# A change to a kernel

A Trainium2 kernel in raw Bass. Each change is traced through the code before it is run; then its result is given, and at the end why.

## The inputs

From the reference program:

~~~python
kernel_name = 'mk_conv_preact_d2_conv_nchw256_7bfb95'
~~~

The reference program's inputs, by name, type and shape:

~~~text
x: float32 [4, 256, 64, 64]
L0_conv_gamma: float32 [256]
L0_conv_beta: float32 [256]
L0_conv_w_qkv: float32 [384, 256]
L0_conv_w_out: float32 [256, 128]
L0_conv_b_out: float32 [256]
L1_conv_w_off: float32 [18, 256, 3, 3]
L1_conv_b_off: float32 [18]
L1_conv_w: float32 [256, 256, 3, 3]
L1_conv_b: float32 [256]
L1_conv_gn_w: float32 [256]
L1_conv_gn_b: float32 [256]
~~~

## The kernel

This version passes the check below. Parts that the changes do not touch are left out, as marked.

~~~python
import concourse.bass as bass
from concourse import mybir
from contextlib import ExitStack
F32 = mybir.dt.float32
F16 = mybir.dt.float16
I32 = mybir.dt.int32
U32 = mybir.dt.uint32
RMAX = bass.bass_isa.ReduceOp.max
ACT = mybir.ActivationFunctionType
ALU = mybir.AluOpType
AX = mybir.AxisListType
B, C, H, W = 4, 256, 64, 64
P = 128
CC = C // P
N = H * W
NC = 512
CHUNKS = N // NC
HEADS, DH = 4, 32
HID = HEADS * DH
SCALE = DH ** -0.5
JT = N // P
K, TAPS = 3, 9
HP, WP = H + 2, W + 2
EPS = 1e-5
GROUP = C // 32
TILES = N // P
LEAD = WP + 1
PTILES = HP * WP // P
PGROUPS = [4] * (PTILES // 4) + [PTILES % 4]
OFFS = 2 * TAPS
CT = NC // P
SUBS = 2
STEPS = SUBS * TAPS
ST = CT // SUBS
MAX_UNITS = CT * HEADS * CHUNKS
LIFT = 2.0 ** 11
ONE = 2.0 ** 15
ROWS = 3 * DH + 3
RING = 3
SUMG = 2
NCORN = 6
NEG_AT = JT - HEADS
SLOTS = STEPS + 2
FROM = 2
SLOT_OF = {FROM + v * (JT - 2 - FROM) // SLOTS: v for v in range(SLOTS)}
def max_plan(conv):
    plan, left = [0] * JT, MAX_UNITS
    for jt in range(FROM, NEG_AT):
        plan[jt] = min(left, (5 if jt in SLOT_OF else 5) if conv else 5)
        left -= plan[jt]
    assert left == 0
    return plan
def build(nc, x, gamma, beta, wqkvT, woutT, bout, woffT, boff, wcT, bconv, gnw, gnb,
          ident_c, gmean_c, all_c, base_c, out):
    xv = x.rearrange("b (cc p) h w -> b p cc (h w)", p=P)
    ov = out.rearrange("b (cc p) h w -> b p cc (h w)", p=P)
    qkp = nc.dram_tensor("qk_parts", (2, 2, HID, N), F16).ap()
    x1s = nc.dram_tensor("x1_scratch", (B, P, CC, N), F32).ap()
    ys = nc.dram_tensor("y_scratch", (P, CC, N), F32).ap()
    tab = nc.dram_tensor("corner_table", (LEAD + HP * WP, 4 * C), F32).ap()
    ctx = ExitStack()
    with ctx:
        def sb(name, shape, dt=F32):
            return ctx.enter_context(nc.sbuf_tensor(name, shape, dt))
        ident = sb("ident", [P, P])
        identh = sb("identh", [P, P], F16)
        gmean = sb("gmean", [P, P])
        allmean = sb("allmean", [P, P])
        ones = sb("ones", [P, DH])
        base = sb("base", [P, TILES, OFFS])
        wqkv = sb("wqkv", [P, CC, 3 * HID])
        wout = sb("wout", [P, C])
        woff = sb("woff", [P, CC * TAPS, DH])
        wc = sb("wc", [P, CC * TAPS, C])
        vecs = sb("vecs", [P, 6, CC])
        v_gamma, v_beta, v_bout, v_bconv, v_gnw, v_gnb = (vecs[:, i, :] for i in range(6))
        v_boff = sb("v_boff", [P, 1])
        kk = sb("kk", [P, HP * WP * CC * 2], F16)
        kst = kk[:, 0:HEADS * N].rearrange("p (h j) -> p h j", h=HEADS)
        qkf = kk[:, 0:2 * 2 * N].bitcast(F32).rearrange("p (w n) -> p w n", w=2)
        h1 = kk[:, :].bitcast(F32).rearrange("p (cc y x) -> p cc y x", cc=CC, x=WP)
# ... lines 82 to 84 left out
        quarter = [wide[:, i * HEADS * NC:(i + 1) * HEADS * NC] for i in range(4)]
        vsb = sb("vsb", [P, JT, HID])
        qn = sb("qn", [P, HEADS, NC], F16)
        qc = sb("qc", [P, HEADS, NC], F16)
        pflat = [sb(f"probs{i}", [P, HEADS * NC])[:, :] for i in range(2)] + [quarter[0]]
        probs = [t.rearrange("p (h n) -> p h n", h=HEADS) for t in pflat]
        psums = [t.rearrange("p (h n) -> p h n", h=HEADS) for t in quarter[1:3]]
        parts = [sb(f"parts{i}", [P, 2, NC], F16) for i in range(4)]
# ... lines 93 to 122 left out
        ps = ctx.enter_context(nc.psum_tensor("ps", [P, 8, NC], F32))
        banks = [ps[:, i, :] for i in range(8)]
        S, MX = banks[0:2], banks[2:4]
        PV, SUM, VT, Y = banks[4:8]
        WIDE = [ps[:, 2 * i:2 * i + 2, :].rearrange("p b n -> p (b n)") for i in range(3)]
        VB = banks[6:8]
        sems = []
        def sem(name):
            s = ctx.enter_context(nc.semaphore(name))
            sems.append(s)
            return s
# ... lines 134 to 147 left out
        mx_full, mx_read, neg_ready = sem("mx_full"), sem("mx_read"), sem("neg_ready")
        s_full, exp_done, p_used = (sem(n) for n in ("s_full", "exp_done", "p_used"))
        attn_ready, proj_full, x1_ready = sem("attn_ready"), sem("proj_full"), sem("x1_ready")
        idx_ready, w_ready, blend_chain = sem("idx_ready"), sem("w_ready"), sem("blend_chain")
        sum_used, offT_read = sem("sum_used"), sem("offT_read")
        gathered = [sem(f"gathered{i}") for i in range(NCORN)]
        p_added, first_corner = sem("p_added"), sem("first_corner")
        blended, vt_full, vt_sb, conv_done, y_ready = (
            sem(n) for n in ("blended", "vt_full", "vt_sb", "conv_done", "y_ready"))
# ... lines 157 to 161 left out
        def clear():
            nc.gpsimd.dma_reset(range(gathered[0].num, gathered[-1].num + 1))
            nc.gpsimd.sem_clear(range(sems[0].num, sems[-1].num + 1))
            nc.all_engine_barrier()
        def linker(dve):
            n = [0]
            def link(ins):
                n[0] += 1
                ins.then_inc(chain, 1)
                dve.wait_ge(chain, n[0])
            return link
        def dve_moments(link, stats):
            for c in range(CC):
                link(nc.vector.bn_aggr(mv[:, c, :], stats[:, c, :, :].rearrange("p a s -> p (a s)")))
            link(nc.vector.tensor_tensor(mom[:, 1, :], mv[:, :, 0], mv[:, :, 0], ALU.mult))
            link(nc.vector.tensor_tensor(mom[:, 1, :], mom[:, 1, :], mv[:, :, 1], ALU.add))
            nc.vector.tensor_copy(mom[:, 0, :], mv[:, :, 0]).then_inc(mom_ready, 1)
        def pe_group_means(pe, n):
            pe.wait_ge(mom_ready, n)
            nc.tensor.matmul(VT[:, 0:2 * CC], gmean[:, :], mom[:, :, :].rearrange("p s c -> p (s c)"),
                             start=True, stop=True).then_inc(grp_ready, 1)
        def act_root(act, n):
            act.wait_ge(root_in, n)
            nc.scalar.activation(sm[:, 1, :], sm[:, 0, :], ACT.Sqrt).then_inc(root_out, 1)
        def dve_rsqrt(dve, link, out_ap, n):
            dve.wait_ge(root_out, n)
            link(nc.vector.reciprocal(sm[:, 2, :], sm[:, 1, :]))
            link(nc.vector.tensor_tensor(sm[:, 3, :], sm[:, 2, :], sm[:, 2, :], ALU.mult))
            link(nc.vector.tensor_tensor(sm[:, 3, :], sm[:, 3, :], sm[:, 0, :], ALU.mult))
            link(nc.vector.tensor_scalar(sm[:, 3, :], sm[:, 3, :], -0.5, 1.5, ALU.mult, ALU.add))
            link(nc.vector.tensor_tensor(out_ap, sm[:, 3, :], sm[:, 2, :], ALU.mult))
        def dve_group_var(dve, link, n):
            dve.wait_ge(grp_ready, n)
            link(nc.vector.tensor_copy(gm[:, :, :].rearrange("p s c -> p (s c)"), VT[:, 0:2 * CC]))
            link(nc.vector.tensor_tensor(sm[:, 4, :], gm[:, 0, :], gm[:, 0, :], ALU.mult))
            link(nc.vector.tensor_tensor(sm[:, 5, :], gm[:, 1, :], sm[:, 4, :], ALU.subtract))
            nc.vector.tensor_scalar(sm[:, 0, :], sm[:, 5, :], EPS, None, ALU.add).then_inc(root_in, 1)
        def dve_affine(link, dst, rate, weight, bias, done):
            if weight is not None:
                link(nc.vector.tensor_tensor(dst[:, 0, :], rate, weight, ALU.mult))
            link(nc.vector.tensor_tensor(sm[:, 7, :], gm[:, 0, :], dst[:, 0, :], ALU.mult))
            if bias is None:
                nc.vector.tensor_scalar(dst[:, 1, :], sm[:, 7, :], -1.0, None, ALU.mult).then_inc(done, 1)
            else:
                nc.vector.tensor_tensor(dst[:, 1, :], bias, sm[:, 7, :], ALU.subtract).then_inc(done, 1)
        with nc.Block() as block:
            @block.sync
            def _(sp):
                loads = [(ident[:, :], ident_c), (gmean[:, :], gmean_c), (allmean[:, :], all_c),
                         (base[:, :, :], base_c), (wqkv[:, :, :], wqkvT), (wout[:, :], woutT),
                         (wc[:, :, :], wcT)]
                loads += [(vecs[:, i, :], v) for i, v in enumerate((gamma, beta, bout, bconv, gnw, gnb))]
                for dst, src in loads:
                    sp.dma_start(dst, src).then_inc(loaded, 16)
                sp.wait_ge(ones_set, 3)
                sp.dma_start(woff[:, :, 0:OFFS], woffT).then_inc(loaded, 16)
                for t in range(4):
                    sp.dma_start(v_boff[DH * t:DH * t + OFFS, :], boff).then_inc(loaded, 16)
                n = 16 * (len(loads) + 5)
                sp.wait_ge(ring_zero, 1)
                rows = LEAD + HP * WP - PTILES * P
                sp.dma_start(tab[PTILES * P:LEAD + HP * WP, :], corners[0][0:rows, :]).then_inc(stored[0], 16)
                sp.dma_start(tab[0:LEAD, :], corners[0][0:LEAD, :]).then_inc(stored[0], 16)
                sp.wait_ge(stored[0], 32)
                sp.wait_ge(loaded, n)
            @block.gpsimd
            def _(pool):
                nc.gpsimd.memset(ones[:, :], 1.0).then_inc(ones_set, 1)
                nc.gpsimd.memset(woff[:, :, :], 0.0).then_inc(ones_set, 1)
                nc.gpsimd.memset(v_boff[:, :], 0.0).then_inc(ones_set, 1)
                nc.gpsimd.memset(corners[0][:, :], 0.0).then_inc(ring_zero, 1)
            @block.vector
            def _(dve):
                dve.wait_ge(loaded, 16 * 18)
                nc.vector.tensor_copy(identh[:, :], ident[:, :]).then_inc(chain, 1)
        clear()
        def load_q(sp, n):
            cols = bass.ds(n * NC, NC)
            for r, part in enumerate((0, 0, 1)):
                sp.dma_start(qn[DH * r:DH * (r + 1), :, :],
                             qkp[0, part, :, cols].rearrange("(h c) j -> c h j", h=HEADS)).then_inc(q_loaded, 16)
        def pe_max(pe, u, MX=MX):
            t, h, j = u // (HEADS * CHUNKS), u // CHUNKS % HEADS, u % CHUNKS
            if u >= len(MX):
                pe.wait_ge(mx_read, u - len(MX) + 1)
            nc.tensor.matmul(MX[u % len(MX)], qn[0:3 * DH, h, t * P:(t + 1) * P], kst[0:3 * DH, h, j * NC:(j + 1) * NC],
                             start=True, stop=True).then_inc(mx_full, 1)
        def dve_max(dve, u, MX=MX):
            dve.wait_ge(mx_full, u + 1)
            nc.vector.reduce_max(mx[:, u // CHUNKS, u % CHUNKS:u % CHUNKS + 1], MX[u % len(MX)],
                                 AX.X).then_inc(mx_read, 1)
        def dve_neg(dve, link, units, per_row):
            dve.wait_ge(mx_read, units)
            link(nc.vector.reduce_max(neg[:, :], mx[:, :, 0:per_row], AX.X))
            link(nc.vector.tensor_scalar(neg[:, :], neg[:, :], -1.0 / ONE, None, ALU.mult))
            link(nc.vector.tensor_copy(negp[:, :, 0], neg[:, :]))
            link(nc.vector.tensor_tensor(neg2[:, :], neg[:, :], negp[:, :, 0], ALU.subtract))
            link(nc.vector.tensor_copy(negp[:, :, 1], neg2[:, :]))
            nc.vector.tensor_tensor(negp[:, :, 2], neg2[:, :], negp[:, :, 1], ALU.subtract).then_inc(neg_ready, 1)
        def pe_neg(pe, h, units):
            if h == 0:
                pe.wait_ge(neg_ready, 1)
            if h >= 2:
                pe.wait_ge(mx_read, units + h - 1)
            for t in range(CT):
                ins = nc.tensor.matmul(MX[h % 2][3 * DH:ROWS, t * P:(t + 1) * P], negp[:, t * HEADS + h, :],
                                       identh[:, :], start=True, stop=True, tile_position=(0, 3 * DH))
            ins.then_inc(mx_full, 1)
        def dve_neg_rows(dve, h, units):
            dve.wait_ge(mx_full, units + h + 1)
            nc.vector.tensor_copy(qn[3 * DH:ROWS, h, :], MX[h % 2][3 * DH:ROWS, :]).then_inc(mx_read, 1)
        def dve_take_q(dve):
            nc.vector.tensor_copy(qc[0:ROWS, :, :], qn[0:ROWS, :, :])
        PAIRS = CHUNKS // 2
        PUNITS = CT * HEADS * PAIRS
        VUNITS = JT // 4
        def first_max(b, fb):
            with nc.Block() as block:
                @block.sync
                def _(sp):
                    if fb is not None:
                        finish_loads(sp, fb)
                @block.tensor
                def _(pe):
                    if fb is not None:
                        pe_group_means(pe, 1)
                    if b is not None:
                        for u in range(PUNITS):
                            th, j = divmod(u, PAIRS)
                            t, h = divmod(th, HEADS)
                            if u >= 3:
                                pe.wait_ge(mx_read, u - 2)
                            for i in range(2):
                                cols = slice((2 * j + i) * NC, (2 * j + i + 1) * NC)
                                ins = nc.tensor.matmul(WIDE[u % 3][:, i * NC:(i + 1) * NC],
                                                       qn[0:3 * DH, h, t * P:(t + 1) * P], kst[0:3 * DH, h, cols],
                                                       start=True, stop=True)
                            ins.then_inc(mx_full, 1)
                        for h in range(HEADS):
                            pe_neg(pe, h, PUNITS)
                @block.scalar
                def _(act):
                    if fb is not None:
                        act_root(act, 1)
                        act.wait_ge(aff_ready, 1)
                        for i in range(CHUNKS):
                            finish_act(act, i)
                @block.vector
                def _(dve):
                    link = linker(dve)
                    if fb is not None:
                        dve_moments(link, st)
                        dve_group_var(dve, link, 1)
                        dve_rsqrt(dve, link, sm[:, 6, :], 1)
                        dve_affine(link, aff, sm[:, 6, :], v_gnw, v_gnb, aff_ready)
                    if b is not None:
                        for u in range(PUNITS):
                            dve.wait_ge(mx_full, u + 1)
                            nc.vector.reduce_max(mx[:, u // PAIRS, u % PAIRS:u % PAIRS + 1], WIDE[u % 3], AX.X)\
                                .then_inc(mx_read, 1)
                            if fb is not None and u % 8 == 7:
                                finish_dve(dve, u // 8)
                        dve_neg(dve, link, PUNITS, PAIRS)
                        for h in range(HEADS):
                            dve_neg_rows(dve, h, PUNITS)
                        dve.wait_ge(mx_read, PUNITS + HEADS)
                        dve_take_q(dve)
                    else:
                        for n in range(CHUNKS):
                            finish_dve(dve, n)
            clear()
        fbufs = [t.rearrange("p (a c n) -> p a c n", a=2, c=CC) for t in pflat[0:2]]
        def finish_loads(sp, b):
            def load(n):
                if n >= 2:
                    sp.wait_ge(stored[n % 2], 16 * (n // 2))
                cols = slice(n * NC, (n + 1) * NC)
                sp.dma_start(fbufs[n % 2][:, 0, :, :], ys[:, :, cols]).then_inc(in_loaded[n % 2], 16)
                sp.dma_start(fbufs[n % 2][:, 1, :, :], x1s[b, :, :, cols]).then_inc(in_loaded[n % 2], 16)
            load(0)
            for n in range(CHUNKS):
                if n + 1 < CHUNKS:
                    load(n + 1)
                sp.wait_ge(out_ready[n % 2], CC * (n // 2 + 1))
                sp.dma_start(ov[b, :, :, n * NC:(n + 1) * NC], fbufs[n % 2][:, 0, :, :]).then_inc(stored[n % 2], 16)
            for i in range(2):
                sp.wait_ge(stored[i], 16 * CHUNKS // 2)
        def finish_act(act, n):
            act.wait_ge(in_loaded[n % 2], 32 * (n // 2 + 1))
            for c in range(CC):
                nc.scalar.activation(fbufs[n % 2][:, 1, c, :], fbufs[n % 2][:, 1, c, :], ACT.Identity,
                                     bias=aff[:, 1, c:c + 1]).then_inc(norm_act, 1)
        def finish_dve(dve, n):
            dve.wait_ge(norm_act, CC * (n + 1))
            for c in range(CC):
                y = fbufs[n % 2][:, 0, c, :]
                nc.vector.scalar_tensor_tensor(y, y, aff[:, 0, c:c + 1], fbufs[n % 2][:, 1, c, :],
                                               ALU.mult, ALU.add).then_inc(out_ready[n % 2], 1)
        def chunk(b, ic, attn, prev, nxt, conv):
            plan = max_plan(conv) if nxt else [0] * JT
            slot = SLOT_OF if conv else {}
            mx_banks = MX if conv else MX + [VT, Y]
            with nc.Block() as block:
                @block.sync
                def _(sp):
                    if prev:
                        sp.dma_start(xr[:, :, :], xv[b, :, :, bass.ds(ic * NC - NC, NC)]).then_inc(loaded, 16)
                    if nxt:
                        load_q(sp, ic + 1)
                    if prev:
                        sp.wait_ge(x1_ready, CC)
                        sp.dma_start(x1s[b, :, :, bass.ds(ic * NC - NC, NC)], xr[:, :, :]).then_inc(stored[0], 16)
                    if conv:
                        for s in range(SUBS):
                            sp.wait_ge(y_ready, CC * (s + 1))
                            sp.dma_start(ys[:, :, bass.ds(ic * NC + s * ST * P, ST * P)], yc[s][:, :, :])\
                                .then_inc(stored[1], 16)
                    if prev:
                        sp.wait_ge(stored[0], 16)
                    if nxt:
                        sp.wait_ge(q_loaded, 16 * 3)
                    if conv:
                        sp.wait_ge(stored[1], 16 * SUBS)
                @block.gpsimd
                def _(pool):
                    if conv:
                        nc.gpsimd.tensor_copy(idxc[:, :], widx[:, :, :].rearrange("p t k -> p (t k)")
                                              [:, bass.ds(ic * CT * TAPS, CT * TAPS)]).then_inc(idx_ready, 1)
                        pool.wait_ge(idx_ready, 1)
                    def gather(s):
                        for i in range(ST):
                            u = s * ST + i
                            col = (s // TAPS * ST + i) * TAPS + s % TAPS
                            if u >= NCORN:
                                pool.wait_ge(blended, u - NCORN + 1)
                            nc.gpsimd.indirect_dma_start(
                                corners[u % NCORN][:, :], None, tab,
                                bass.IndirectOffsetOnAxis(ap=idxc[:, col:col + 1].bitcast(U32), axis=0))\
                                .then_inc(gathered[u % NCORN], 16)
                    ahead = NCORN // ST
                    if conv:
                        for s in range(ahead):
                            gather(s)
                    for jt in range(JT):
                        g, r = divmod(jt, SUMG)
                        if attn and r and jt < JT - SUMG:
                            n = g * (SUMG - 1) + r - 1
                            pool.wait_ge(exp_done, HEADS * (jt + 1))
                            if r == 1 and g >= 2:
                                pool.wait_ge(sum_used, g - 1)
                            if r > 1:
                                pool.wait_ge(p_added, n)
                            left = probs[(jt - 1) % RING] if r == 1 else psums[g % 2]
                            nc.gpsimd.tensor_tensor(psums[g % 2], left, probs[jt % RING], ALU.add).then_inc(p_added, 1)
                        v = slot.get(jt)
                        if v is not None and v + ahead < STEPS:
                            gather(v + ahead)
                    if conv:
                        for i in range(NCORN):
                            pool.wait_ge(gathered[i], 16 * (ST * STEPS // NCORN))
                @block.scalar
                def _(act):
                    if conv:
                        act.wait_ge(w_ready, 1)
                    def first(s):
                        if s >= 3:
                            act.wait_ge(vt_full, s - 2)
                        for i in range(ST):
                            u = s * ST + i
                            col = (s // TAPS * ST + i) * TAPS + s % TAPS
                            act.wait_ge(gathered[u % NCORN], 16 * (u // NCORN + 1))
                            nc.scalar.activation(vpix[s % 3][:, i, :], corners[u % NCORN][:, 0:C], ACT.Copy,
                                                 scale=wcur[:, 0, col:col + 1]).then_inc(first_corner, 1)
                    def evacuate(s):
                        act.wait_ge(vt_full, s + 1)
                        if s >= 2:
                            act.wait_ge(conv_done, s - 1)
                        nc.scalar.activation(vT[s % 2][:, :, :].rearrange("p c n -> p (c n)"), VT,
                                             ACT.Copy).then_inc(vt_sb, 1)
                    def finish(sub):
                        act.wait_ge(conv_done, TAPS * (sub + 1))
                        for o in range(CC):
                            nc.scalar.activation(yc[sub][:, o, :], Y[:, o * ST * P:(o + 1) * ST * P], ACT.Identity,
                                                 bias=v_bconv[:, o:o + 1]).then_inc(y_ready, 1)
                    for jt in range(JT):
                        v = slot.get(jt)
                        for h in range(HEADS):
                            if attn:
                                u = jt * HEADS + h
                                if h == 0 and jt >= RING:
                                    g, r = divmod(jt - RING, SUMG)
                                    act.wait_ge(p_used, jt - RING + 1)
                                    act.wait_ge(p_added, g * (SUMG - 1) + max(1, r))
                                act.wait_ge(s_full, u + 1)
                                nc.scalar.activation(probs[jt % RING][:, h, :], S[u % 2], ACT.Exp,
                                                     scale=escale[:, :]).then_inc(exp_done, 1)
                            if h == 1 and v is not None:
                                if v == 0:
                                    first(0)
                                if v + 1 < STEPS:
                                    first(v + 1)
                        if v is not None:
                            if 1 <= v <= STEPS:
                                evacuate(v - 1)
                            if v == TAPS + 1:
                                finish(0)
                        if conv and jt == JT - 1:
                            finish(1)
                    if attn:
                        act.wait_ge(sum_used, JT // SUMG + 1)
                        nc.scalar.activation(rsum[:, :], SUM, ACT.Copy).then_inc(attn_ready, 1)
                @block.vector
                def _(dve):
                    link = linker(dve)
                    if conv:
                        nc.vector.tensor_copy(wcur[:, :, :], wall[:, :, :, :].rearrange("p q t k -> p q (t k)")
                                              [:, :, bass.ds(ic * CT * TAPS, CT * TAPS)]).then_inc(w_ready, 1)
                        dve.wait_ge(w_ready, 1)
                    if prev:
                        link(nc.vector.reciprocal(rsum[:, :], rsum[:, :]))
                        nc.vector.tensor_tensor(an[:, :], an[:, :], rsum[:, :], ALU.mult).then_inc(norm_dve, 1)
                    def project():
                        dve.wait_ge(loaded, 16)
                        for o in range(CC):
                            dve.wait_ge(proj_full, o + 1)
                            nc.vector.scalar_tensor_tensor(xr[:, o, :], (VT, Y)[o], v_bout[:, o:o + 1], xr[:, o, :],
                                                           ALU.add, ALU.add).then_inc(x1_ready, 1)
                        for o in range(CC):
                            dve.wait_ge(x1_ready, o + 1)
                            nc.vector.bn_stats(st1[:, o, bass.ds(ic - 1, 1), :].rearrange("p a s -> p (a s)"),
                                               xr[:, o, :])
                    def y_stats(sub):
                        dve.wait_ge(y_ready, CC * (sub + 1))
                        for o in range(CC):
                            nc.vector.bn_stats(st[:, o, bass.ds(ic * SUBS + sub, 1), :].rearrange("p a s -> p (a s)"),
                                               yc[sub][:, o, :])
                    def blend(s, q):
                        for i in range(ST):
                            u = s * ST + i
                            col = (s // TAPS * ST + i) * TAPS + s % TAPS
                            v = vpix[s % 3][:, i, :]
                            if q == 1:
                                dve.wait_ge(gathered[u % NCORN], 16 * (u // NCORN + 1))
                                dve.wait_ge(first_corner, u + 1)
                            else:
                                dve.wait_ge(blend_chain, (s * 2 + q - 2) * ST + i + 1)
                            nc.vector.scalar_tensor_tensor(v, corners[u % NCORN][:, q * C:(q + 1) * C],
                                                           wcur[:, q, col:col + 1], v, ALU.mult, ALU.add)\
                                .then_inc(blended if q == 3 else blend_chain, 1)
                    unit = 0
                    for jt in range(JT):
                        v = slot.get(jt)
                        step = v if v is not None and v < STEPS else None
                        for n in range(max(plan[jt], 3)):
                            if n < plan[jt]:
                                dve_max(dve, unit, mx_banks)
                                unit += 1
                            if step is not None and n < 3:
                                blend(step, n + 1)
                        if prev and jt == FROM - 1:
                            project()
                        if v == TAPS + 2:
                            y_stats(0)
                        if conv and jt == JT - 1:
                            y_stats(1)
                        if nxt and jt == NEG_AT - 1:
                            dve_neg(dve, link, MAX_UNITS, CHUNKS)
                        if nxt and jt >= NEG_AT:
                            dve_neg_rows(dve, jt - NEG_AT, MAX_UNITS)
                    if nxt:
                        dve.wait_ge(mx_read, MAX_UNITS + HEADS)
                        dve.wait_ge(q_loaded, 16 * 3)
                        dve.wait_ge(s_full, JT * HEADS)
                        dve_take_q(dve)
                    if attn:
                        dve.wait_ge(p_used, JT)
                        nc.vector.tensor_copy(an[:, :], PV).then_inc(attn_ready, 1)
                @block.tensor
                def _(pe):
                    def turn(s):
                        pe.wait_ge(blended, ST * (s + 1))
                        if s:
                            pe.wait_ge(vt_sb, s)
                        elif prev:
                            pe.wait_ge(x1_ready, 1)
                        for c in range(CC):
                            for i in range(ST):
                                ins = nc.tensor.transpose(VT[:, (c * ST + i) * P:(c * ST + i + 1) * P],
                                                          vpix[s % 3][:, i, c * P:(c + 1) * P], ident[:, :])
                        ins.then_inc(vt_full, 1)
                    def convolve(s, c):
                        sub, tap = divmod(s, TAPS)
                        if c == 0:
                            pe.wait_ge(vt_sb, s + 1)
                            if tap == 0 and sub:
                                pe.wait_ge(y_ready, CC * sub)
                            if s == 0 and prev:
                                pe.wait_ge(x1_ready, CC)
                        for o in range(CC):
                            ins = nc.tensor.matmul(Y[:, o * ST * P:(o + 1) * ST * P],
                                                   wc[:, c * TAPS + tap, o * P:(o + 1) * P], vT[s % 2][:, c, :],
                                                   start=tap == 0 and c == 0 and o == 0,
                                                   stop=tap == TAPS - 1 and c == CC - 1, skip_group_check=True)
                        if c == CC - 1:
                            ins.then_inc(conv_done, 1)
                    def scores(jt, h):
                        u = jt * HEADS + h
                        if u >= 2:
                            pe.wait_ge(exp_done, u - 1)
                        nc.tensor.matmul(S[u % 2], kst[0:ROWS, h, jt * P:(jt + 1) * P], qc[0:ROWS, h, :], start=True,
                                         stop=True).then_inc(s_full, 1)
                    def weigh(jt):
                        pe.wait_ge(exp_done, HEADS * (jt + 1))
                        for h in range(HEADS):
                            band = slice(h * DH, (h + 1) * DH)
                            ins = nc.tensor.matmul(PV[band, :], vsb[:, jt, band], probs[jt % RING][:, h, :],
                                                   start=jt == 0, stop=jt == JT - 1, tile_position=(0, h * DH),
                                                   skip_group_check=True)
                        ins.then_inc(p_used, 1)
                    def sum_keys(added, start, stop):
                        for h in range(HEADS):
                            ins = nc.tensor.matmul(SUM[h * DH:(h + 1) * DH, :], ones[:, :], added[:, h, :],
                                                   start=start, stop=stop, tile_position=(0, h * DH),
                                                   skip_group_check=True)
                        ins.then_inc(sum_used, 1)
                    def add_up(g):
                        pe.wait_ge(p_added, (SUMG - 1) * (g + 1))
                        sum_keys(psums[g % 2], g == 0, False)
                    unit = 0
                    for jt in range(JT):
                        if nxt and jt == FROM:
                            pe.wait_ge(q_loaded, 16 * 3)
                            if prev and not conv:
                                pe.wait_ge(x1_ready, CC)
                        units = list(range(unit, unit + plan[jt]))
                        unit += plan[jt]
                        v = slot.get(jt)
                        def maxima(m=1):
                            for _ in range(m):
                                if units:
                                    pe_max(pe, units.pop(0), mx_banks)
                        if attn:
                            scores(jt, 0)
                        maxima()
                        if v is not None and v >= 2:
                            convolve(v - 2, 0)
                        if attn:
                            scores(jt, 1)
                        maxima()
                        if attn and jt:
                            weigh(jt - 1)
                        if len(units) > 2:
                            maxima()
                        if attn:
                            scores(jt, 2)
                        maxima(1)
                        if v is not None and 1 <= v <= STEPS:
                            turn(v - 1)
                        if attn and jt > SUMG and (jt - 1) % SUMG == 0:
                            add_up((jt - 1) // SUMG - 1)
                        if attn:
                            scores(jt, 3)
                        maxima()
                        if v is not None and v >= 2:
                            convolve(v - 2, 1)
                        maxima(len(units))
                        if prev and jt == FROM - 1:
                            pe.wait_ge(norm_dve, 1)
                            for o in range(CC):
                                nc.tensor.matmul((VT, Y)[o], wout[:, o * P:(o + 1) * P], an[:, :], start=True,
                                                 stop=True).then_inc(proj_full, 1)
                        if nxt and jt >= NEG_AT:
                            pe_neg(pe, jt - NEG_AT, MAX_UNITS)
                    if attn:
                        sum_keys(probs[(JT - 2) % RING], False, False)
                        weigh(JT - 1)
                        sum_keys(probs[(JT - 1) % RING], False, True)
            clear()
        def load_k(sp, h, units):
            for i in range(4):
                sp.wait_ge(stored[i], 16 * units // 4)
            for r, part in enumerate((0, 1, 0)):
                sp.dma_start(kst[DH * r:DH * (r + 1), h:h + 2, :],
                             qkp[1, part, h * DH:(h + 2) * DH, :].rearrange("(h c) j -> c h j", h=2))\
                    .then_inc(k_loaded, 16)
        def between(pb, b):
            pre = 1 if pb is not None else 0
            with nc.Block() as block:
                @block.sync
                def _(sp):
                    if pb is not None:
                        for c in range(CC):
                            sp.dma_start(xs[:, c, :], x1s[pb, :, c, :]).then_inc(loaded, 16)
                        sp.wait_ge(norm_act, 1)
                        sp.wait_ge(norm_dve, 1)
                    if b is not None:
                        for c in range(CC):
                            sp.dma_start(xs[:, c, :], xv[b, :, c, :]).then_inc(x_loaded, 16)
                    if pb is not None:
                        for g, m in enumerate(PGROUPS):
                            sp.wait_ge(px_act, g + 1)
                            sp.wait_ge(px_dve, min(g + 1, PTILES // 4))
                            for q in range(4):
                                first = LEAD + 4 * g * P - (q // 2 * WP + q % 2)
                                dst = tab[first:first + m * P, q * C:(q + 1) * C].rearrange("(t p) c -> p t c", p=P)
                                src = corners[g % 4][:, 0:m * C].rearrange("p (t c) -> p t c", t=m)
                                sp.dma_start(dst, src).then_inc(px_stored[g % 4], 16)
                    if b is not None:
                        for i in range(2 * CHUNKS):
                            which, n = 1 - i // CHUNKS, i % CHUNKS
                            sp.wait_ge(qk_lo, i + 1)
                            sp.dma_start(qkp[which, :, :, n * NC:(n + 1) * NC].rearrange("r p n -> p r n"),
                                         parts[i % 4][:, :, :]).then_inc(stored[i % 4], 16)
                            if i == CHUNKS - 1:
                                load_k(sp, 2, CHUNKS)
                        load_k(sp, 0, 2 * CHUNKS)
                        load_q(sp, 0)
                        sp.wait_ge(k_loaded, 16 * 6)
                        sp.wait_ge(q_loaded, 16 * 3)
                        sp.wait_ge(x_loaded, 16 * CC)
                    if pb is not None:
                        for i in range(4):
                            sp.wait_ge(px_stored[i], 64 * len(PGROUPS[i::4]))
                @block.gpsimd
                def _(pool):
                    if pb is not None:
                        for c in range(CC):
                            nc.gpsimd.memset(h1[:, c, 0, :], 0.0)
                            nc.gpsimd.memset(h1[:, c, HP - 1, :], 0.0)
                            nc.gpsimd.memset(h1[:, c, 1:HP - 1, 0:1], 0.0)
                            nc.gpsimd.memset(h1[:, c, 1:HP - 1, WP - 1:WP], 0.0).then_inc(ring_zero, 1)
                    if b is not None:
                        pool.wait_ge(amax_ready, 1)
                        nc.gpsimd.partition_all_reduce(pow2[:, :], amax2[:, :], P, RMAX).then_inc(amax_all, 1)
                        for h, units in ((2, CHUNKS), (0, 2 * CHUNKS)):
                            pool.wait_ge(qk_lo, units)
                            nc.gpsimd.memset(kst[3 * DH:ROWS, h:h + 2, :], ONE).then_inc(ones_set, 1)
                @block.scalar
                def _(act):
                    if pb is not None:
                        act_root(act, 1)
                        act.wait_ge(aff_ready, 1)
                        act.wait_ge(loaded, 16 * CC)
                        nc.scalar.activation(h1[:, 0, 1:H + 1, 1:W + 1],
                                             xs[:, 0, :].rearrange("p (y x) -> p y x", x=W), ACT.Identity,
                                             bias=aff[:, 1, 0:1], scale=aff[:, 0, 0:1]).then_inc(norm_act, 1)
                        for r in range(2):
                            act.wait_ge(off_full, r + 1)
                            nc.scalar.activation(pflat[0][:, r * NC:(r + 1) * NC], S[r], ACT.Identity,
                                                 bias=v_boff[:, :]).then_inc(off_sb, 1)
                    if b is not None:
                        act_root(act, pre + 1)
                        act_root(act, pre + 2)
                        act.wait_ge(aff_ready, pre + 1)
                        nc.scalar.activation(xs[:, 0, :], xs[:, 0, :], ACT.Identity, bias=affx[:, 1, 0:1],
                                             scale=affx[:, 0, 0:1]).then_inc(norm_act, 1)
                    if pb is not None:
                        for j in range(0, PTILES // 2, 2):
                            if j >= 8:
                                act.wait_ge(px_stored[j // 2 % 4], 64 * (j // 8))
                            act.wait_ge(px_full, j + 1)
                            nc.scalar.activation(corners[j // 2 % 4][:, 0:NC], banks[4 + j % 4], ACT.Copy)\
                                .then_inc(px_act, 1)
                    if b is not None:
                        for i in range(2 * CHUNKS):
                            which, n = 1 - i // CHUNKS, i % CHUNKS
                            act.wait_ge(qk_ps, i + 1)
                            nc.scalar.activation(qkf[:, which, n * NC:(n + 1) * NC], banks[i % 4], ACT.Copy)\
                                .then_inc(qk_sb, 1)
                        def act_values(act, i):
                            act.wait_ge(v_ps, i + 1)
                            nc.scalar.activation(vsb[:, 4 * i:4 * i + 4, :].rearrange("p j c -> p (j c)"),
                                                 VB[i % 2], ACT.Copy).then_inc(v_sb, 1)
                        act.wait_ge(lift_ready, 1)
                        for i in range(2 * CHUNKS):
                            which, n = 1 - i // CHUNKS, i % CHUNKS
                            if i >= 4:
                                act.wait_ge(stored[i % 4], 16 * (i // 4))
                            act.wait_ge(qk_sb, i + 1)
                            nc.scalar.activation(parts[i % 4][:, 0, :], qkf[:, which, n * NC:(n + 1) * NC], ACT.Copy,
                                                 scale=lift[:, which:which + 1]).then_inc(qk_hi, 1)
                            if i % 2:
                                act_values(act, i // 2)
                @block.tensor
                def _(pe):
                    if pb is not None:
# ... lines 748 to 751 left out
                        for r in range(2):
                            for c in range(CC):
                                for tap in range(TAPS):
                                    ky, kx = divmod(tap, K)
                                    for t in range(4):
                                        y0 = 8 * (4 * r + t) + ky
                                        ins = nc.tensor.matmul(
                                            S[r][DH * t:DH * (t + 1), :], woff[:, c * TAPS + tap, :],
                                            h1[:, c, y0:y0 + 8, kx:kx + W], start=c == 0 and tap == 0,
                                            stop=c == CC - 1 and tap == TAPS - 1, tile_position=(0, DH * t),
                                            skip_group_check=True)
                            ins.then_inc(off_full, 1)
                    if b is not None:
                        pe_group_means(pe, pre + 1)
                    if pb is not None:
                        for r in range(2):
                            pe.wait_ge(off_sb, r + 1)
                            for q in range(4):
                                ins = nc.tensor.transpose(MX[r][:, q * P:(q + 1) * P],
                                                          pflat[0][:, r * NC + q * P:r * NC + (q + 1) * P], ident[:, :])
                            ins.then_inc(offT_full, 1)
                    if b is not None:
                        pe.wait_ge(mom_ready, pre + 2)
                        nc.tensor.matmul(VT[:, 4 * CC:5 * CC], allmean[:, :], sm[:, 9, :], start=True, stop=True)\
                            .then_inc(grp_ready, 1)
                        pe.wait_ge(root_in, pre + 2)
                    if pb is not None:
                        for j in range(PTILES // 2):
                            if j >= 4:
                                pe.wait_ge(px_dve if j % 2 else px_act, (j - 4) // 2 + 1)
                            for i in range(2):
                                for c in range(CC):
                                    e0 = (2 * j + i) * P
                                    ins = nc.tensor.transpose(
                                        banks[4 + j % 4][:, (i * CC + c) * P:(i * CC + c + 1) * P],
                                        h1flat[:, c, e0:e0 + P], ident[:, :])
                            ins.then_inc(px_full, 1)
                    if b is not None:
                        pe.wait_ge(norm_act, pre + 1)
# ... lines 791 to 794 left out
                        for i in range(2 * CHUNKS):
# ... lines 796 to 798 left out
                            for c in range(CC):
                                ins = nc.tensor.matmul(banks[i % 4], wqkv[:, c, which * HID:(which + 1) * HID],
                                                       xs[:, c, n * NC:(n + 1) * NC], start=c == 0, stop=c == CC - 1)
                            ins.then_inc(qk_ps, 1)
                        for i in range(VUNITS):
                            if i >= 2:
                                pe.wait_ge(v_sb, i - 1)
                            elif pb is not None:
                                pe.wait_ge(px_act, (PTILES // 2 + 1) // 2)
                                pe.wait_ge(px_dve, PTILES // 4)
                            for q in range(4):
                                j = 4 * i + q
                                for c in range(CC):
                                    ins = nc.tensor.matmul(VB[i % 2][:, q * P:(q + 1) * P],
                                                           xs[:, c, j * P:(j + 1) * P], wqkv[:, c, 2 * HID:3 * HID],
                                                           start=c == 0, stop=c == CC - 1)
                            ins.then_inc(v_ps, 1)
                @block.vector
                def _(dve):
# ... lines 818 to 828 left out
                    if b is not None:
                        dve.wait_ge(x_loaded, 16 * CC)
                        for c in range(CC):
                            for n in range(CHUNKS):
                                ins = nc.vector.bn_stats(st1[:, c, n, :], xs[:, c, n * NC:(n + 1) * NC])
                        link(ins)
                        dve_moments(link, st1)
                        dve_group_var(dve, link, pre + 1)
# ... lines 837 to 839 left out
                        dve.wait_ge(grp_ready, pre + 2)
                        link(nc.vector.reduce_sum(sm[:, 10, 0:1], VT[:, 4 * CC:5 * CC], AX.X))
                        link(nc.vector.tensor_scalar(sm[:, 0, 0:1], sm[:, 10, 0:1], EPS, None, ALU.add))
                        nc.vector.tensor_copy(sm[:, 0, 1:2], sm[:, 0, 0:1]).then_inc(root_in, 1)
# ... lines 844 to 862 left out
                    if b is not None:
                        for i in range(2 * CHUNKS):
                            which, n = 1 - i // CHUNKS, i % CHUNKS
                            dve.wait_ge(qk_sb, i + 1)
                            nc.vector.reduce_max(amax[:, which, n:n + 1], qkf[:, which, n * NC:(n + 1) * NC], AX.X,
                                                 apply_absolute_value=True).then_inc(amax_read, 1)
                        dve.wait_ge(amax_read, 2 * CHUNKS)
                        link(nc.vector.reduce_max(amax2[:, :], amax[:, :, :], AX.X))
                        nc.vector.tensor_scalar(amax2[:, :], amax2[:, :], 1e-30, None, ALU.max).then_inc(amax_ready, 1)
                        dve.wait_ge(amax_all, 1)
                        link(nc.vector.tensor_scalar(pow2[:, :].bitcast(I32), pow2[:, :].bitcast(I32), 0x7F800000, None,
# ... lines 874 to 888 left out
        def sample_points(link):
# ... lines 890 to 911 left out
            link(nc.vector.tensor_copy(widx[:, :, :], t0v))
        def attend(b, conv):
            chunk(b, 0, True, False, True, conv)
            with nc.Fori(1, CHUNKS - 1) as ic:
                chunk(b, ic, True, True, True, conv)
            chunk(b, CHUNKS - 1, True, True, False, conv)
            chunk(b, CHUNKS, False, True, False, False)
# ... lines 919 to 933 left out
def kernel(**inputs):
# ... lines 935 to 939 left out
    def halves(v):
        return v.reshape(CC, P).T
# ... lines 942 to 966 left out
    args = [nc.dram_tensor(f"in_{k}", v.shape, _mybir.dt.float32, kind="ExternalInput").ap() for k, v in arrays.items()]
    out = nc.dram_tensor("out_0", (B, C, H, W), _mybir.dt.float32, kind="ExternalOutput").ap()
# ... lines 969 to 972 left out
~~~

## The check

Each version is built for the chip and then run in the instruction-level simulator with its race detector on. The run must end, and the outputs must be finite and agree with the reference within bounds. A version can fail by a data race, a semaphore race, a deadlock, NaN or inf, wrong values, a read of memory that it has not written, or a refusal by the build. The simulator fills memory that was never written with NaN and refuses most reads of bytes that still belong to an earlier tile. The race detector takes semaphore waits and drains, with what follows from them, as order. Queue order serves between TensorE's matmuls and transposes, except in the row-tile case below; on another engine it does not order a compute instruction's write after an earlier compute instruction's read, whatever the distance. It also counts as data races, when nothing orders them, two engines on one PSUM bank and 32-partition quadrant, reads included; two matmuls from different row tiles of one tiling mode into one bank and quadrant; and two Pool instructions in which different Q7 cores both read or both write the same 16 partitions, the cores being counted from each operand's start partition. A wait on an engine's compute instruction covers its earlier compute instructions. Most reads of SBUF or PSUM bytes last written under another tensor's name are refused, padding included.

## Change 1, to the kernel above

~~~diff
--- before.py
+++ after.py
@@ -37,7 +37,7 @@
 ONE = 2.0 ** 15
 ROWS = 3 * DH + 3
 RING = 3
-SUMG = 2
+SUMG = 4
 NCORN = 6
 NEG_AT = JT - HEADS
 SLOTS = STEPS + 2
@@ -360,7 +360,8 @@
         def chunk(b, ic, attn, prev, nxt, conv):
             plan = max_plan(conv) if nxt else [0] * JT
             slot = SLOT_OF if conv else {}
-            mx_banks = MX if conv else MX + [VT, Y]
+            mx_banks = MX if conv else MX + [Y]
+            s_banks = [S[u % 2] if conv or u < FROM * HEADS else (S + [VT])[u % 3] for u in range(JT * HEADS)]
             with nc.Block() as block:
                 @block.sync
                 def _(sp):
@@ -451,9 +452,10 @@
                                 if h == 0 and jt >= RING:
                                     g, r = divmod(jt - RING, SUMG)
                                     act.wait_ge(p_used, jt - RING + 1)
-                                    act.wait_ge(p_added, g * (SUMG - 1) + max(1, r))
+                                    if g < JT // SUMG - 1:
+                                        act.wait_ge(p_added, g * (SUMG - 1) + max(1, r))
                                 act.wait_ge(s_full, u + 1)
-                                nc.scalar.activation(probs[jt % RING][:, h, :], S[u % 2], ACT.Exp,
+                                nc.scalar.activation(probs[jt % RING][:, h, :], s_banks[u], ACT.Exp,
                                                      scale=escale[:, :]).then_inc(exp_done, 1)
                             if h == 1 and v is not None:
                                 if v == 0:
@@ -468,7 +470,7 @@
                         if conv and jt == JT - 1:
                             finish(1)
                     if attn:
-                        act.wait_ge(sum_used, JT // SUMG + 1)
+                        act.wait_ge(sum_used, JT // SUMG - 1 + SUMG)
                         nc.scalar.activation(rsum[:, :], SUM, ACT.Copy).then_inc(attn_ready, 1)
                 @block.vector
                 def _(dve):
@@ -566,24 +568,29 @@
                             ins.then_inc(conv_done, 1)
                     def scores(jt, h):
                         u = jt * HEADS + h
-                        if u >= 2:
-                            pe.wait_ge(exp_done, u - 1)
-                        nc.tensor.matmul(S[u % 2], kst[0:ROWS, h, jt * P:(jt + 1) * P], qc[0:ROWS, h, :], start=True,
+                        earlier = max((n for n in range(u) if s_banks[n] is s_banks[u]), default=None)
+                        if earlier is not None:
+                            pe.wait_ge(exp_done, earlier + 1)
+                        elif prev and u >= FROM * HEADS:
+                            pe.wait_ge(x1_ready, 1)
+                        nc.tensor.matmul(s_banks[u], kst[0:ROWS, h, jt * P:(jt + 1) * P], qc[0:ROWS, h, :], start=True,
                                          stop=True).then_inc(s_full, 1)
+                    def sum_keys(added, start, stop):
+                        for h in range(HEADS):
+                            ins = nc.tensor.matmul(SUM[h * DH:(h + 1) * DH, :], ones[:, :], added[:, h, :],
+                                                   start=start, stop=stop, tile_position=(0, h * DH),
+                                                   skip_group_check=True)
+                        ins.then_inc(sum_used, 1)
                     def weigh(jt):
                         pe.wait_ge(exp_done, HEADS * (jt + 1))
+                        if jt >= JT - SUMG:
+                            sum_keys(probs[jt % RING], False, jt == JT - 1)
                         for h in range(HEADS):
                             band = slice(h * DH, (h + 1) * DH)
                             ins = nc.tensor.matmul(PV[band, :], vsb[:, jt, band], probs[jt % RING][:, h, :],
                                                    start=jt == 0, stop=jt == JT - 1, tile_position=(0, h * DH),
                                                    skip_group_check=True)
                         ins.then_inc(p_used, 1)
-                    def sum_keys(added, start, stop):
-                        for h in range(HEADS):
-                            ins = nc.tensor.matmul(SUM[h * DH:(h + 1) * DH, :], ones[:, :], added[:, h, :],
-                                                   start=start, stop=stop, tile_position=(0, h * DH),
-                                                   skip_group_check=True)
-                        ins.then_inc(sum_used, 1)
                     def add_up(g):
                         pe.wait_ge(p_added, (SUMG - 1) * (g + 1))
                         sum_keys(psums[g % 2], g == 0, False)
@@ -633,9 +640,7 @@
                         if nxt and jt >= NEG_AT:
                             pe_neg(pe, jt - NEG_AT, MAX_UNITS)
                     if attn:
-                        sum_keys(probs[(JT - 2) % RING], False, False)
                         weigh(JT - 1)
-                        sum_keys(probs[(JT - 1) % RING], False, True)
             clear()
         def load_k(sp, h, units):
             for i in range(4):
~~~

### Trace

1. The hunks, in order.
 - `SUMG` goes from 2 to 4. It steers the Pool adds into `psums`, the ACT waits on `p_added`, `add_up`, and the final sums.
 - `mx_banks` without conv shrinks to banks 2, 3, 7. A new list `s_banks` gives scores banks 0, 1, and from u=8 without conv also VT (bank 6).
 - ACT guards its `p_added` wait with `g < JT // SUMG - 1` and reads `s_banks[u]`.
 - ACT's last `sum_used` wait becomes `JT // SUMG - 1 + SUMG`.
 - `scores` takes its wait from the previous user of its bank, or from `x1_ready`.
 - `sum_keys` moves above `weigh`, which now calls it for jt >= 28.
 - The two trailing `sum_keys` calls go.

2. Pool adds with JT=32. The condition `r and jt < JT - SUMG` gives jt=1,2,3, 5,6,7, ... 25,26,27, so 21 increments of `p_added`. At jt=1: n=0, psums[0] = probs[0]+probs[1], value 1. At jt=2: r=2, `pool.wait_ge(p_added, 1)`, psums[0] += probs[2], value 2. At jt=3: wait 2, value 3. Middle, jt=14: g=3, r=2, n=10. Earlier increments are 9 from groups 0..2 plus one at jt=13, which makes 10. Last, jt=27: n=20, then 21.
 Is the new in-place accumulation ordered? The Trainium skill's GPSIMD page warns that consecutive Pool instructions are no barrier between cores. Here every dependent add waits on its predecessor's semaphore, and all operands cover the same 128 partitions, so each core keeps its own 16.

3. Could psums be overwritten before PE reads it? Group g writes psums[g%2] first at r=1, after `sum_used >= g-1`. `add_up` runs at jt=5,9,...,29 with argument (jt-1)//4-1 = 0..6. The new calls in `weigh` start with weigh(28), issued at jt=29, after add_up(5) at jt=25. So sum_used values 1..6 belong to add_up(0..5). Group 6 waits for 5, which is add_up(4), the reader of psums[0]; 6%2=0 matches. Group 2 waits for 1, add_up(0). That PE read itself followed `p_added` 3, so write after write is ordered too.

4. Does add_up see the finished group? It waits `(SUMG-1)*(g+1)`: 3 for g=0, 21 for g=6. These are the values after the jt=3 and jt=27 adds. Nothing is read early.

5. ACT reuse of the three probs slots. At jt=3: j=0, g=0, r=0, waits `p_used` 1 and `p_added` 1; the jt=1 add read probs[0]. At jt=4: j=1, r=1, waits 1, the same add. At jt=5: j=2, r=2, waits 2. At jt=6: j=3, waits 3. At jt=18: j=15, g=3, r=3, waits 12, the jt=15 add. At jt=30: j=27, g=6, r=3, waits 21. At jt=31: j=28, g=7, the guard skips `p_added`; asking for 22 would never be met. Who reads probs of jt=28? Only PE, in weigh(28), where `sum_keys` precedes the PV matmuls and the last of those raises `p_used` to 29. ACT waits for 29, and a wait on an engine's compute instruction covers its earlier compute instructions, so the slot is free.

6. Do all keys enter SUM once? Groups 0..6 hold jt 0..27; weigh adds 28, 29, 30, 31. The order on PE is add_up(0) with start=True, ..., add_up(5), weigh(28), add_up(6), weigh(29), weigh(30), weigh(31) with stop. Only the first has start, in each of the four quadrants. The PSUM page says the following matmuls accumulate where bits are set, and each call writes the same 512 columns of its quadrant. weigh(28) coming before add_up(6) only alters the order of addition. sum_used totals 7+4 = 11, and ACT waits 8-1+4 = 11, whose last increment is weigh(31)'s sum. The later PV matmuls use bank 4, while ACT reads bank 5.

7. Score banks without conv. u=0..7 use banks 0,1. At u=8, 8%3=2 gives VT; u=9 bank 0, u=10 bank 1, u=11 VT. The objects in `S + [VT]` are the same ones each time, so `is` finds matches. Waits: u=2 → exp_done 1; u=9, earlier=6 → 7; u=10, earlier=7 → 8; u=11, earlier=8 → 9; u=127, bank S[1], earlier=124 → 125. Each equals the exponential that read the bank's previous contents. ACT reads `s_banks[u]` after `s_full` u+1, from the same list.

8. Who else holds VT? With prev, PE writes VT and Y at the end of jt=1, and `project` reads VT on DVE, giving x1_ready 1. scores(2,0) is u=8, has no earlier user, and waits `x1_ready` 1, so neither a PE overwrite nor an ACT read can meet the DVE read. Without prev (ic=0) no projection exists and `clear()` stands before the block. With conv, `s_banks` stays on S, so turns and evacuations keep VT. Can the new wait hang? DVE reaches `project` at jt=1 with plan 0 there, needing only `loaded`, `norm_dve` work and `proj_full`, all issued before u=8.

9. Maxima with three banks: `u >= 3` waits mx_read u-2. u=3 waits 1, for bank 2; u=127 waits 125, unit 124, the same residue. DVE uses the same list. Y is guarded by `x1_ready` CC at jt=2. Is VT still touched by a maximum? No entry remains. `pe_neg` uses the outer MX after neg_ready, when all 128 units are read. The plan gives 5 per jt from 2 on, 25 times, then 3: 128.

10. Cycles. ACT at jt needs Pool adds no later than jt-2 (j=4g, add at 4g+1, ACT at 4g+3). Before that add, Pool can sit in a gather of slot jt-3 or earlier, which waits for blends of that same slot. Those need maxima from PE at that jt and `first(v)`, issued by ACT one slot earlier. PE at that point needs exponentials up to its own jt, already issued by ACT. add_up at 4g+5 needs the add at 4g+3, again behind. Pool at 4g+1 needs add_up(g-2) at PE jt 4g-3. add_up(6) at jt=29 needs jt=27's add, and the last gather is at v=14 (jt=21). No loop closes.

11. Operands: `sum_keys` on probs has the same shape and dtype as the removed calls, and is defined before `weigh` is called. Exponentials read VT as [P, 512] fp32 like S; ACT may read PSUM. Column tiles share a bank only in different quadrants with one row tile. No memory is added, and the partly omitted functions do not use the altered lists in their printed lines.

12. Weighing: counts, bank reuse and accumulation all close. The riskiest new access is the score matmul into VT at u=8, beside DVE's projection read, closed by `pe.wait_ge(x1_ready, 1)`. Next is the slot of probs 28 at jt=31, closed by `p_used` 29. The forecast is that the version passes.

Verdict before the run: it passes the check (chance of passing: 93 in 100).

### Result

The version passed the check.

## Why change 1 passed

A near version deadlocked:

~~~text
DeadlockException: Deadlock detected!
simulate(): machine quiescent with 56 timeline(s) still parked — deadlock:
  core 0 I-2461: parked on SemWait { wait: SyncWait { sync_type: semaphore, id: 139, ant_name: Some("x1_ready"), wait_mode: sem_ge_imm, wait_value: Some(2), wait_reg: None }, receive_overhead_ns: 0 }
  core 0 I-2467: parked on SemWait { wait: SyncWait { sync_type: semaphore, id: 135, ant_name: Some("exp_done"), wait_mode: sem_ge_imm, wait_value: Some(8), wait_reg: None }, receive_overhead_ns: 35 }
[cut]
~~~

From that version to this one:

~~~diff
--- before.py
+++ after.py
@@ -572,5 +572,5 @@
                         if earlier is not None:
                             pe.wait_ge(exp_done, earlier + 1)
-                        elif u and prev:
+                        elif prev and u >= FROM * HEADS:
                             pe.wait_ge(x1_ready, 1)
                         nc.tensor.matmul(s_banks[u], kst[0:ROWS, h, jt * P:(jt + 1) * P], qc[0:ROWS, h, :], start=True,
~~~

Without conv, scores take VT as a third bank from u=8, while the projection of the previous chunk also uses VT. `scores(2, 0)` is u=8, has no earlier entry in `s_banks`, and takes `elif prev and u >= FROM * HEADS`, so it waits for `x1_ready` 1. That increment comes from DVE's `project()` reading VT for o=0, so the score matmul cannot overwrite or collide with that read. PE issues the projection at the end of jt=1, before u=8, so the wait can be met.

The near version had `elif u and prev`. There u=1 is the first use of bank S[1] and also finds no earlier entry, with or without conv. PE would stop at `scores(0, 1)`, before the projection matmuls that raise `proj_full`; DVE's `project()` needs those before it raises `x1_ready`.

The message prints a wait for `x1_ready` 2, likely SP's `sp.wait_ge(x1_ready, CC)`, and one for `exp_done` 8, likely Pool's wait at jt=1. Both would follow from PE's stop; PE's own wait for 1 is likely in the cut part. The deciding rule comes from the code: an in-order engine must not wait for an increment that depends on its own later instruction. The pass itself says nothing of a chip.

The trace in hindsight. The forecast was right. One clause of step 10 is false for slot 0: `first(0)` is issued in slot 0 itself, not one slot earlier. It waits only for gathers that Pool issues before its loop, so the step's conclusion stands. Step 8 decided it: u=8 is the first score in VT, it waits for `x1_ready` 1, and the projection is issued before it. That is the spot the near version broke by catching u=1 as well. Recounted and equal: 21 increments of `p_added`, 11 of `sum_used`, 128 maxima, waits 7, 8 and 9 for u=9, 10 and 11, and 12 and 21 for ACT at jt=18 and jt=30. The result settles step 10's question of a cycle for the simulated run. No step rested on left-out lines.

To carry over. When a score bank is borrowed from a projection, check which first uses the guard catches: it must cover the first use of the borrowed bank and none that the same engine issues before the projection it waits for.
